# A change to a kernel

A Trainium2 kernel in raw Bass. Each change is traced through the code before it is run; then its result is given, and at the end why.

## The inputs

From the reference program:

~~~python
kernel_name = 'mk_adaln_d1_jaxref_r4_26d60f'
~~~

The reference program's inputs, by name, type and shape:

~~~text
L0_attn_X: float32 [2, 1024, 512]
L0_attn_W_in: float32 [512, 1536]
L0_attn_b_in: float32 [1536]
L0_attn_W_out: float32 [512, 512]
L0_attn_b_out: float32 [512]
L0_attn_gamma: float32 [512]
L0_attn_beta: float32 [512]
L0_ffn_gate_w: float32 [512, 8]
L0_ffn_w_gate: float32 [8, 512, 352]
L0_ffn_w_up: float32 [8, 512, 352]
L0_ffn_w_down: float32 [8, 352, 512]
L0_ffn_sw_gate: float32 [512, 704]
L0_ffn_sw_up: float32 [512, 704]
L0_ffn_sw_down: float32 [704, 512]
L0_c: float32 [2, 512]
L0_wmod: float32 [512, 3072]
~~~

## The kernel

This version passes the check below. Parts that the changes do not touch are left out, as marked.

~~~python
import numpy as np
import concourse.bass as bass
from concourse import mybir
from contextlib import ExitStack
F32, F32R, I32 = mybir.dt.float32, mybir.dt.float32r, mybir.dt.int32
ALU, ACT, AX = mybir.AluOpType, mybir.ActivationFunctionType, mybir.AxisListType
P = 128
B, S, D = 2, 1024, 512
T = B * S
NT = T // P
GT = 4
GN = GT * P
NG = T // GN
DC = D // P
ROT = D // 2
EPS = 1e-5
E, H, HS = 8, 352, 704
SM = [min(P, HS - P * m) for m in range(-(-HS // P))]
RM = [min(P, H - P * m) for m in range(-(-H // P))]
NS, NR = len(SM), len(RM)
CT = 5
CAP = CT * P
# ... lines 23 to 28 stand in the diff
WEIGHTS = ["sa", "ca", "K", "V", "ga", "sb", "cb", "gb", "Q", "O"]
PIECES = [(w, h) for w in WEIGHTS for h in range(2)]
PIECES += [(w, k) for k in range(DC) for w in ("sgate", "sup")]
PIECES += [("sdown", k) for k in range(NS // 2)]
MODS = [w for w in WEIGHTS if w in MOD]
EARLY = 8
SPLITS = [p for p in PIECES if p[0] not in MOD]
def build(nc, X, W_in, b_in, W_out, b_out, gamma, beta, gate_w, w_gate, w_up, w_down,
          sw_gate, sw_up, sw_down, c, wmod, cos_t, sin_t, out):
    def dram(name, shape, dt=F32):
        return nc.dram_tensor(name, shape, dt, kind="Internal").ap()
    mod_d = dram("mod_d", [B, 6 * D])
# ... lines 41 to 47 stand in the diff
        def sem(name):
            return ctx.enter_context(nc.semaphore(name))
        def region(stack):
            return lambda name, shape, dt=F32: stack.enter_context(nc.sbuf_tensor(name, shape, dt))
        sb = region(ctx)
        with ExitStack() as r_phase:
            al = region(r_phase)
            ew0 = al("ew0", [P, 2, EW], F32R)
            ht0 = al("ht0", [P, 2, DC, CAP], F32R)
            picked = al("picked", [P, CT, D])
        with ExitStack() as start:
            al = region(start)
            al("xt_head", [P, NG // 2, 2 * DC * GN])
            early = al("early", [P, EARLY, 2 * D])
        xt = sb("xt", [P, NG, 2, DC, GN], F32R)
        with ExitStack() as a1_phase:
            al = region(a1_phase)
            wkv = al("wkv", [P, 2, 2, DC, D], F32R)
            cos = al("cos", [P, S])
            sin = al("sin", [P, S])
            sq = al("sq", [P, 2, GN])
        with ExitStack() as r_phase:
            ew1 = region(r_phase)("ew1", [P, 2, EW], F32R)
        sgu = sb("sgu", [P, 2, DC, 2 * HS], F32R)
        UP_LAST, UP_COL = HS, HS + SM[-1]
        bc_s = sb("bc_s", [P, B, D])
        bc_c = sb("bc_c", [P, B, D])
        bc_ga = sb("bc_ga", [P, B, D])
        bc_gb = sb("bc_gb", [P, B, D])
        bout, mabs = bc_gb[:, 0, :], bc_gb[0:B, 1, :]
        ident = sb("ident", [P, P])
        ones = sb("ones", [P, P])
        upper = sb("upper", [P, P])
        nhalf = sb("nhalf", [P, 2 * GT])
        cT = sb("cT", [P, DC, B])
        scT = sb("scT", [P, DC, B])
        gb_col = sb("gb_col", [P, 2, DC])
        b_col = sb("b_col", [P, 3, DC])
        a_part = sb("a_part", [P, NG, DC])
        a_col = sb("a_col", [P, B, 2, DC])
        st6 = sb("st6", [P, GT, 6])
        mv = sb("mv", [P, GT, 2])
        ve = sb("ve", [P, GT])
        rs = sb("rs", [P, GT])
        nrm = sb("nrm", [P, GT, 2])
        rnm = sb("rnm", [P, GT, 2])
        wtok = sb("wtok", [P, GT])
        gw = sb("gw", [P, DC, E])
        lg = sb("lg", [P, NT, E])
        cntf = sb("cntf", [P, 2])
        loops = sb("loops", [P, 1], I32)
        gi = sb("gi", [P, 2, CT], I32)
# ... lines 100 to 105 stand in the diff
                al1 = region(a1_phase)
                rows1 = al1("rows1", [P, GT, D])
                rk = al1("rk", [P, 2, GN])
                rv = al1("rv", [P, 2, GN])
            wq = al("wq", [P, 2, DC, D], F32R)
            with ExitStack() as a1_phase:
                al1 = region(a1_phase)
# ... lines 113 to 115 left out
            wo = al("wo", [P, 2, DC, D], F32R)
            with ExitStack() as a1_phase:
                al1 = region(a1_phase)
                atmp = al1("atmp", [P, 2, GN])
                kt = al1("kt", [P, 2, DC, GN])
                v03 = al1("v03", [P, GN])
                mrow = al1("mrow", [B, D])
            qa = al("qa", [P, 2, DC, GN], F32R)
# ... lines 124 to 129 stand in the diff
            with ExitStack() as r_phase:
                al2 = region(r_phase)
                gtR = al2("gtR", [P, 2, NR, CAP], F32R)
                y = al2("y", [P, CT, D])
                gsel = al2("gsel", [P, CT, D])
                ht1 = al2("ht1", [P, 2, DC, CAP], F32R)
            sd = al("sd", [P, 2, NS, D], F32R)
            gtS = al("gtS", [P, 2, NS, GN], F32R)
            xrow = al("xrow", [P, 2, D])
            srow = al("srow", [P, 2, D])
            with ExitStack() as routing:
                al2 = region(routing)
                iota8 = al2("iota8", [P, NT, E])
                sc = al2("sc", [P, NT, E])
                eq = al2("eq", [P, NT, E])
                oh = al2("oh", [P, 2, NT, E])
                both = al2("both", [P, NT, E])
# ... lines 147 to 162 stand in the diff
        a1_rows = (rows, rows1)
        ygate = bc_gb
        bank = [ctx.enter_context(nc.psum_tensor(f"bank{i}", [P, GN], F32)) for i in range(8)]
        T_BANKS, KV_BANKS, NORM_BANK, W_BANK = (0, 1), (2, 3, 4, 5), 6, 7
        GATE_BANKS, UP_BANKS, DOWN_BANKS, RT_BANKS = (2, 4), (3, 5), (6, 7), (0, 1)
        Q_BANKS, Y_BANKS, LG_BANK, FIRST_BANKS = (2, 3, 4), (6, 7, 0, 5), 1, (2, 3, 4, 5)
        def t2_bank(g, k):
            if g == NG - 1:
                return bank[Y_BANKS[k]]
            return bank[Q_BANKS[(DC * (g + 2) + 1 + k) % 3] if k < 2 else Y_BANKS[k]]
        def s_down_bank(t):
            return bank[(6, 7, 0)[t % 3] if t < NT - GT else (6, 7)[t % 2]]
# ... lines 175 to 193 left out
        w_mm, a_done, a_ready = sem("w_mm"), sem("a_done"), sem("a_ready")
        q_mm, qa_hi, qa_lo, y_mm = sem("q_mm"), sem("qa_hi"), sem("qa_lo"), sem("y_mm")
        base_in = [sem(f"base_in{j}") for j in range(GT)]
        x2_ready, h2_half, h2_ready = sem("x2_ready"), sem("h2_half"), sem("h2_ready")
# ... lines 198 to 204 stand in the diff
        slots_ready, loops_ready, cols_ready = sem("slots_ready"), sem("loops_ready"), sem("cols_ready")
        s_gu_mm, s_silu, s_mul, s_hi, s_lo = sem("s_gu_mm"), sem("s_silu"), sem("s_mul"), sem("s_hi"), sem("s_lo")
        s_down_mm, s_row = sem("s_down_mm"), sem("s_row")
        x2_in = [sem(f"x2_in{i}") for i in range(2)]
# ... lines 209 to 211 left out
        gi_ready, si_ready, picked_in = sem("gi_ready"), sem("si_ready"), sem("picked_in")
# ... lines 213 to 235 left out
        def split_views(n, part):
            w, h = PIECES[n]
            src = piece_slot(n)
            if w in ("sgate", "sup"):
                if w == "sgate":
                    return [(sgu[:, part, h, 0:HS], src[:, 0:HS])]
                full = HS - SM[-1]
                return [(sgu[:, part, h, UP_LAST:UP_COL], src[:, full:HS]), (sgu[:, part, h, UP_COL:], src[:, 0:full])]
            if w == "sdown":
                return [(sd[0:SM[m], part, m, :], src[0:SM[m], (m % 2) * D:(m % 2 + 1) * D]) for m in (2 * h, 2 * h + 1)]
            ks = slice(2 * h, 2 * h + 2)
            src = src.rearrange("p (k n) -> p k n", k=2)
            if w == "O":
                return [(wo[:, part, ks, :], src)]
            dst = wq[:, part, ks, :] if w == "Q" else wkv[:, part, w == "V", ks, :]
            return [(dst[:, :, 0:ROT].rearrange("p k (two f) -> p k two f", two=2),
                     src[:, :, 0:ROT].rearrange("p k (f two) -> p k two f", two=2)),
# ... lines 253 to 255 left out
        def _(sp):
            def load_piece(n):
# ... lines 258 to 271 left out
                if w == "sdown":
                    at = 2 * h * P
# ... lines 274 to 277 left out
                    else:
                        sp.dma_start(dst[:, 0, :], sw_down[at:at + P, :]).then_inc(piece_in[n % 2], 16)
                        sp.dma_start(dst[0:SM[-1], 1, :], sw_down[at + P:HS, :]).then_inc(piece_in[n % 2], 16)
# ... lines 281 to 286 left out
                else:
                    col = D * ("Q", "K", "V").index(w) if w in "QKV" else D * MOD.index(w)
# ... lines 289 to 299 left out
            def store_mod(i):
                col = D * MOD.index(MODS[i])
                sp.wait_ge(mod_row, i - 1)
                sp.dma_start(mod_d[:, col:col + D], mrow[:, :]).then_inc(mod_out, 16)
            def spread_mod(i):
                w = MODS[i]
                col = D * MOD.index(w)
# ... lines 307 to 313 left out
                sp.dma_start(dst[:, :, :], mod_d[:, col:col + D].partition_broadcast(P)).then_inc(bc_in[i], 16)
# ... lines 315 to 373 left out
            for g in range(NG):
# ... lines 375 to 380 left out
                for j in range(GT):
# ... lines 382 to 384 left out
                    sp.wait_ge(h2_ready, t + 1)
                    sp.dma_start(tile_rows(h2_d, t), hx[:, j, :]).then_inc(h2_out[j], 16)
                if g == 0:
# ... lines 388 to 395 stand in the diff
                sp.wait_ge(x2_out[t % GT], 16 * (t // GT + 1))
                sp.dma_start(xrow[:, t % 2, :], tile_rows(x2_d, t)).then_inc(x2_in[t % 2], 16)
            def store_s(t):
# ... lines 399 to 402 left out
            def load_expert(w, par, pieces=range(3)):
                e = w % E if isinstance(w, int) else sp.snap(w % E)
                before = None if isinstance(w, int) else [sp.snap(3 * w + q - 1) for q in range(3)]
                for q in pieces:
# ... lines 407 to 411 left out
                    if q < 2:
                        src = (w_gate, w_up)[q][bass.ds(e, 1), :, :].rearrange("e (k p) n -> p (e k) n", p=P)
                        dst = ewst[:, slot, 0:DC * H].rearrange("p (k n) -> p k n", k=DC)
                        sp.dma_start(dst, src).then_inc(ew_in[q], 16)
                    else:
                        full = H // P
                        dst = ewst[:, slot, 0:full * D].rearrange("p (k n) -> p k n", k=full)
                        src = w_down[bass.ds(e, 1), 0:full * P, :].rearrange("e (k p) n -> p (e k) n", p=P)
                        sp.dma_start(dst, src).then_inc(ew_in[q], 16)
                        sp.dma_start(ewst[0:RM[-1], slot, full * D:NR * D],
                                     w_down[bass.ds(e, 1), full * P:H, :].rearrange("e p n -> p (e n)"))\
                            .then_inc(ew_in[q], 16)
            sp.wait_ge(t2_lo, NT)
            sp.wait_ge(lg_mm, NG)
            load_x2(0)
# ... lines 427 to 434 stand in the diff
                    load_expert(0, 0, (2,))
                store_s(t)
            sp.wait_ge(loops_ready, 1)
# ... lines 438 to 442 left out
        def _(pool):
            steps = [0]
            def link(ins):
                steps[0] += 1
                ins.then_inc(pool_step, 1)
                pool.wait_ge(pool_step, steps[0])
            for i, begun in enumerate((added, y_ready, down_mm, r_lo, r_mul)):
# ... lines 450 to 453 left out
            pool.affine_select(out=ident[:, :], in_=ident[:, :], compare_op=ALU.not_equal, fill=1.0,
                               base=0, pattern=[[-1, P]], channel_multiplier=1).then_inc(consts, 1)
            pool.wait_ge(consts, 3)
            pool.affine_select(out=upper[:, :], in_=ones[:, :], compare_op=ALU.is_gt, fill=0.0,
                               base=0, pattern=[[1, P]], channel_multiplier=-1).then_inc(consts, 1)
# ... lines 459 to 463 left out
            def add_bias(g, j):
# ... lines 465 to 467 left out
                pool.tensor_tensor(hb_slot(g, j), hx[:, j, :], bout, ALU.add).then_inc(h_read, 1)
            def finish_base(g, j):
                row = a1_rows[g % 2][:, j, :]
                pool.wait_ge(h_read, GT * g + j + 1)
                link(pool.tensor_tensor(hb_slot(g, j), hb_slot(g, j), bc_ga[:, g // (NG // B), :], ALU.mult))
                pool.tensor_tensor(row, row, hb_slot(g, j), ALU.add).then_inc(base_ready, 1)
# ... lines 474 to 486 left out
            def turn_v(g):
                at = slice((g * GN) % S, (g * GN) % S + GN)
# ... lines 489 to 492 left out
                pool.tensor_tensor(rv[:, 0, :], even, cos[:, at], ALU.mult)
                link(pool.tensor_tensor(rv[:, 1, :], odd, sin[:, at], ALU.mult))
                pool.tensor_tensor(even, even, sin[:, at], ALU.mult)
                link(pool.tensor_tensor(odd, odd, cos[:, at], ALU.mult))
                link(pool.tensor_tensor(odd, even, odd, ALU.add))
                pool.tensor_tensor(even, rv[:, 0, :], rv[:, 1, :], ALU.subtract).then_inc(v_turned, 1)
            def token_weights(g):
# ... lines 500 to 503 left out
                pool.tensor_tensor(wtok[:, :], rnm[:, :, 0], rnm[:, :, 1], ALU.mult).then_inc(w_ready, 1)
            def split_kv_lo(n):
                arrived(pool, n)
                pool.wait_ge(hi_done, SPLITS.index(PIECES[n]) + 1)
                for (dst, src), (hi, _) in zip(split_views(n, 1), split_views(n, 0)):
                    last = pool.tensor_tensor(dst, src, hi.bitcast(F32), ALU.subtract)
# ... lines 510 to 532 left out
            for g in range(NG):
                norm_power(2 * NG + g)
                for j in range(GT):
                    pool.wait_ge(h2_half, GT * g + j + 1)
# ... lines 537 to 554 stand in the diff
                if not isinstance(w, int) or w:
                    pool.wait_ge(rt_mm, CT * w)
                pool.nop(nofuse=True)
                for j in range(CT):
                    pool.indirect_dma_start(out=picked[:, j, :], out_offset=None, in_=h2_d,
# ... lines 560 to 566 stand in the diff
                    pool.nop(nofuse=True)
                    pool.indirect_dma_start(out=out, out_offset=bass.IndirectOffsetOnAxis(ap=si[:, par, j:j + 1], axis=0),
                                            in_=y[:, j, :], in_offset=None, compute_op=ALU.add).then_inc(y_out, 16)
                pool.wait_ge(y_out, 16 * CT * (u + 1))
                pool.nop(nofuse=True).then_inc(added, 1)
            pool.wait_ge(cols_ready, 1)
            pool.wait_ge(s_gu_mm, NS * NG)
            for j in range(GT):
                pool.wait_ge(h2_out[j], 16 * NG)
# ... lines 576 to 587 left out
        def _(act):
# ... lines 589 to 594 left out
            def transposed(g):
                for k in range(DC):
# ... lines 597 to 600 left out
                    src = bank[T_BANKS[k % 2]][:, :]
                    nc.scalar.activation(atmp[:, k % 2, :], src, ACT.Identity,
                                         bias=gb_col[:, 1, k:k + 1], scale=gb_col[:, 0, k:k + 1])
                    nc.scalar.activation(xt[:, g, 0, k, :], src, ACT.Identity, bias=gb_col[:, 1, k:k + 1],
                                         scale=gb_col[:, 0, k:k + 1]).then_inc(t_hi, 1)
            def copy_kv(g, n):
# ... lines 607 to 614 left out
                src = bank[KV_BANKS[n % 4]][:, :]
# ... lines 616 to 640 left out
            def scaled_q(g):
                b = g // 2
                act.wait_ge(a_ready, b + 1)
                for m in range(DC):
# ... lines 645 to 654 left out
                    col = dict(bias=a_col[:, b, 1, m:m + 1], scale=a_col[:, b, 0, m:m + 1])
                    nc.scalar.activation(tmp[:, m, :], src, ACT.Identity, **col)
                    nc.scalar.activation(qa[:, 0, m, :], src, ACT.Identity, **col).then_inc(qa_hi, 1)
            def transposed2(g):
                for k in range(DC):
                    n = DC * g + k
                    act.wait_ge(t2_mm, n + 1)
# ... lines 662 to 665 left out
                    nc.scalar.activation(xt[:, g, 0, k, :], src, ACT.Copy).then_inc(t2_hi, 1)
            def s_silu_of(g, m):
                n = NS * g + m
                r = SM[m]
                act.wait_ge(s_gu_mm, n + 1)
                if n >= 3:
                    act.wait_ge(s_lo, n - 2)
                nc.scalar.activation(gbuf[n % 3][0:r, :], bank[GATE_BANKS[m % 2]][0:r, :], ACT.Silu).then_inc(s_silu, 1)
# ... lines 674 to 692 left out
            def expert_hi(w, par, q):
# ... lines 694 to 696 left out
                if not isinstance(w, int):
                    act.wait_ge(down_mm, CT * (w - 1) + 1)
# ... lines 699 to 705 left out
            def picked_hi(w, par, steps):
                for s in steps:
                    act.wait_ge(rt_mm, CT * w + s + 1)
# ... lines 709 to 714 left out
            def select_gb(u, par, j):
                if j == 0:
                    act.wait_ge(wc_ready, u + 1)
                    act.wait_ge(y_ready, CT * u + 1)
# ... lines 719 to 727 left out
            def r_hi_of(u, par, c):
# ... lines 729 to 731 left out
                if c == 0:
                    act.wait_ge(down_mm, CT * u + 1)
# ... lines 734 to 779 left out
        def _(dve):
            steps = [0]
            def link(ins):
                steps[0] += 1
                ins.then_inc(dve_step, 1)
                dve.wait_ge(dve_step, steps[0])
            def split_lo(n):
# ... lines 787 to 790 left out
                for (dst, src), (hi, _) in zip(split_views(n, 1), his):
                    last = dve.tensor_tensor(dst, src, hi.bitcast(F32), ALU.subtract)
# ... lines 793 to 826 left out
            def first_norm(g):
# ... lines 828 to 838 left out
                for j in range(GT):
                    last = dve.tensor_tensor(hx[:, j, :], hx[:, j, :], bc_c[:, b, :], ALU.mult)
                link(last)
                for j in range(GT):
                    dve.tensor_tensor(hx[:, j, :], hx[:, j, :], bc_s[:, b, :], ALU.add).then_inc(h_ready, 1)
# ... lines 844 to 851 left out
            def transposed_lo(g):
                for k in range(DC):
                    dve.wait_ge(t_hi, DC * g + k + 1)
                    dve.tensor_tensor(xt[:, g, 1, k, :], atmp[:, k % 2, :], xt[:, g, 0, k, :].bitcast(F32),
                                      ALU.subtract).then_inc(t_lo, 1)
            def turn_k(g):
                at = slice((g * GN) % S, (g * GN) % S + GN)
# ... lines 859 to 866 left out
            def product(g, m):
# ... lines 868 to 872 left out
                dve.tensor_tensor(k, k, kv_slot(g, 1, m), ALU.mult).then_inc(prod, 1)
            def sum_products(g):
                dve.wait_ge(w_mm, g + 1)
                dve.wait_ge(prod, DC * (g + 1))
                for m in range(DC):
                    weighted = kv_slot(g, 0, m)
                    dve.tensor_tensor_reduce(out=weighted, in0=weighted,
                                             in1=bank[W_BANK][:, :], scale=1.0, scalar=0.0, op0=ALU.mult,
                                             op1=ALU.add, accum_out=a_part[:, g, m:m + 1]).then_inc(a_done, 1)
            def finish_a(b):
# ... lines 883 to 886 left out
                dve.tensor_tensor(a_col[:, b, 1, :], a_col[:, b, 0, :], b_col[:, 2, :], ALU.mult).then_inc(a_ready, 1)
            def first_vectors(b):
                dve.wait_ge(first_mm, 2 * b + 1)
                dve.tensor_copy(bc_s[:, b, :], bank[FIRST_BANKS[2 * b]][:, :]).then_inc(first_read, 1)
                dve.wait_ge(first_mm, 2 * b + 2)
                dve.tensor_scalar_add(bc_c[:, b, :], bank[FIRST_BANKS[2 * b + 1]][:, :], 1.0).then_inc(first_read, 1)
# ... lines 893 to 902 left out
            for g in range(NG):
# ... lines 904 to 926 left out
                dve.tensor_copy(nrm[:, :, :], bank[NORM_BANK][:, 0:2 * GT].rearrange("p (t k) -> p t k", k=2))\
# ... lines 928 to 934 left out
            def qa_lo_parts(g):
                for m in range(DC):
                    dve.wait_ge(qa_hi, DC * g + m + 1)
                    dve.tensor_tensor(qa[:, 1, m, :], tmp[:, m, :], qa[:, 0, m, :].bitcast(F32), ALU.subtract)\
                        .then_inc(qa_lo, 1)
            def residual(g):
                for j in range(GT):
                    t = GT * g + j
                    dve.wait_ge(y_mm, t + 1)
                    link(dve.tensor_tensor(ygate[:, j % 2, :], bank[Y_BANKS[t % GT]][:, :], bc_ga[:, g // (NG // B), :],
                                           ALU.mult))
                    dve.wait_ge(base_in[j], 16 * (g + 1))
                    dve.tensor_tensor(rows[:, j, :], rows[:, j, :], ygate[:, j % 2, :], ALU.add).then_inc(x2_ready, 1)
                dve.wait_ge(x2_ready, GT * (g + 1))
                statistics(rows)
            def ffn_norm(g):
                dve.wait_ge(rs_ready, 2 * NG + g + 1)
                if g:
                    dve.wait_ge(t2_mm, DC * g)
                    for j in range(GT):
                        dve.wait_ge(h2_out[j], 16 * g)
# ... lines 956 to 958 left out
                for j in range(GT):
                    dve.tensor_tensor(hx[:, j, :], hx[:, j, :], bc_c[:, g // (NG // B), :], ALU.mult)\
                        .then_inc(h2_half, 1)
            def transposed2_lo(g):
                for k in range(DC):
# ... lines 964 to 969 stand in the diff
                dve.wait_ge(s_silu, n + 1)
                up = bank[GATE_BANKS[m % 2]][r:P, :] if r == P // 2 else bank[UP_BANKS[m % 2]][0:r, :]
                dve.tensor_tensor(gbuf[n % 3][0:r, :], gbuf[n % 3][0:r, :], up, ALU.mult)\
                    .then_inc(s_mul, 1)
            def s_lo_of(g, m):
# ... lines 975 to 977 left out
                dve.tensor_tensor(gtS[0:r, 1, m, :], gbuf[n % 3][0:r, :], gtS[0:r, 0, m, :].bitcast(F32), ALU.subtract)\
                    .then_inc(s_lo, 1)
            def shared(g):
                for m in range(NS):
                    if g == 0 and m == 4:
                        transposed2_lo(NG - 1)
                    s_mul_of(g, m)
                    if m:
# ... lines 986 to 991 stand in the diff
                for j in tiles:
                    t = GT * g + j
                    dve.wait_ge(s_down_mm, t + 1)
                    link(dve.tensor_tensor(srow[:, t % 2, :], s_down_bank(t)[:, :], bc_gb[:, b, :], ALU.mult))
                    dve.wait_ge(x2_in[t % 2], 16 * (t // 2 + 1))
                    dve.tensor_tensor(xrow[:, t % 2, :], xrow[:, t % 2, :], srow[:, t % 2, :], ALU.add).then_inc(s_row, 1)
            full_e = [P, NT, E]
            def gate_scores():
                dve.wait_ge(lg_mm, NG)
                link(dve.tensor_copy(lg[:, :, :], bank[LG_BANK][:, 0:NT * E].rearrange("p (t e) -> p t e", e=E)))
                link(dve.tensor_reduce(mx[:, 0, :, 0], lg[:, :, :], AX.X, ALU.max))
                dve.tensor_tensor(sc[:, :, :], lg[:, :, :], mx[:, 0, :, :].to_broadcast(full_e), ALU.subtract)\
                    .then_inc(lg_ready, 1)
            def highest_score():
                dve.wait_ge(exp_ready, 1)
                dve.wait_ge(tab_ready, 1)
                link(dve.tensor_reduce(mx[:, 0, :, 0], sc[:, :, :], AX.X, ALU.add))
                link(dve.reciprocal(mx[:, 1, :, 0], mx[:, 0, :, 0]))
                link(dve.tensor_tensor(sc[:, :, :], sc[:, :, :], mx[:, 1, :, :].to_broadcast(full_e), ALU.mult))
                top(0)
                link(dve.scalar_tensor_tensor(sc[:, :, :], oh[:, 0, :, :], -2.0, sc[:, :, :], ALU.mult, ALU.add))
            def second_score():
                top(1)
                dve.tensor_tensor(both[:, :, :], oh[:, 0, :, :], oh[:, 1, :, :], ALU.add).then_inc(both_ready, 1)
            def top(k):
                link(dve.tensor_reduce(wt[:, k, :, 0], sc[:, :, :], AX.X, ALU.max))
                link(dve.tensor_tensor(eq[:, :, :], sc[:, :, :], wt[:, k, :, :].to_broadcast(full_e), ALU.is_equal))
                link(dve.tensor_tensor(eq[:, :, :], eq[:, :, :], iota8[:, :, :], ALU.mult))
                link(dve.tensor_reduce(ix[:, k, :, 0], eq[:, :, :], AX.X, ALU.min))
                link(dve.tensor_tensor(oh[:, k, :, :], iota8[:, :, :], ix[:, k, :, :].to_broadcast(full_e), ALU.is_equal))
            def slots():
                dve.wait_ge(rank_mm, 1)
                src = bank[LG_BANK][:, NT * E:3 * NT * E].rearrange("p (i t e) -> p i t e", i=2, e=E)
                dve.tensor_copy(within[:, :, :], src[:, 0, :, :])
                link(dve.tensor_copy(upto[:, 0, :, :], src[:, 1, :, :]))
                dve.tensor_copy(upto[:, 1, :, :], upto[:, 0, :, :]).then_inc(rank_read, 1)
                dve.wait_ge(rank_read, 1)
                at, step = 1, 1
                while step < NT:
                    dve.tensor_copy(upto[:, 3 - at, 0:step, :], upto[:, at, 0:step, :])
                    link(dve.tensor_tensor(upto[:, 3 - at, step:NT, :], upto[:, at, step:NT, :],
                                           upto[:, at, 0:NT - step, :], ALU.add))
                    at, step = 3 - at, 2 * step
                link(dve.tensor_reduce(cntf[:, 0:1], upto[:, at, NT - 1, :], AX.X, ALU.max))
                link(dve.tensor_single_scalar(cntf[:, 1:2], cntf[:, 0:1], float(CAP), ALU.is_gt))
                for r in range(2, ROUNDS):
                    link(dve.scalar_tensor_tensor(cntf[:, 1:2], cntf[:, 0:1], float(CAP * r), cntf[:, 1:2], ALU.is_gt, ALU.add))
                link(dve.tensor_scalar(cntf[:, 1:2], cntf[:, 1:2], E / 2, E / 2, ALU.mult, ALU.add))
                dve.tensor_copy(loops[:, :], cntf[:, 1:2]).then_inc(loops_ready, 1)
                link(dve.tensor_tensor(upto[:, 0, :, :], upto[:, at, :, :], upto[:, 0, :, :], ALU.subtract))
                link(dve.tensor_tensor(within[:, :, :], within[:, :, :], upto[:, 0, :, :], ALU.add))
                for k in range(2):
                    link(dve.tensor_tensor(upto[:, 1 + k, :, :], oh[:, k, :, :], within[:, :, :], ALU.mult))
                    link(dve.tensor_reduce(rr[:, k, :, 0], upto[:, 1 + k, :, :], AX.X, ALU.add))
                def flat(a):
                    return a[:, :, :, :].rearrange("p k t o -> p (k t o)")
                link(dve.tensor_single_scalar(flat(rd), flat(rr), float(CAP), ALU.is_ge))
                for r in range(2, ROUNDS):
                    link(dve.scalar_tensor_tensor(flat(rd), flat(rr), float(CAP * r), flat(rd), ALU.is_ge, ALU.add))
                link(dve.scalar_tensor_tensor(flat(rr), flat(rd), -float(CAP), flat(rr), ALU.mult, ALU.add))
                link(dve.tensor_single_scalar(flat(qq), flat(rr), float(P), ALU.is_ge))
                for r in range(2, CT):
                    link(dve.scalar_tensor_tensor(flat(qq), flat(rr), float(P * r), flat(qq), ALU.is_ge, ALU.add))
                link(dve.scalar_tensor_tensor(flat(rr), flat(qq), -float(P), flat(rr), ALU.mult, ALU.add))
# ... lines 1056 to 1070 stand in the diff
                slot = (par + q) % 2
                dve.wait_ge(ew_hi, 3 * w + q + 1)
                parts = [(P, lo, hi, 0)]
                if q == 2:
                    full = H // P * D
                    parts = [(P, lo, lo + full, 0), (RM[-1], lo + full, hi, full)]
                for r, a, z, at in parts:
                    last = dve.tensor_tensor(ew[par][0:r, 1, a:z], ewst[0:r, slot, at:at + z - a],
                                             ew[par][0:r, 0, a:z].bitcast(F32), ALU.subtract)
                last.then_inc(ew_lo, 1)
            def picked_lo(w, par, steps):
                for s in steps:
                    dve.wait_ge(rt_hi, CT * w + s + 1)
                    src = bank[RT_BANKS[(par + s) % 2]][:, :]
                    at = (slice(s, s + 1), slice(0, GN)) if s < DC else (slice(0, DC), slice(GN, CAP))
                    src = src.rearrange("p (k t) -> p k t", k=1 if s < DC else DC)
                    dve.tensor_tensor(ht[par][:, 1, at[0], at[1]], src, ht[par][:, 0, at[0], at[1]].bitcast(F32),
                                      ALU.subtract).then_inc(rt_lo, 1)
            def turn_columns(w, par):
                dve.tensor_copy(wc[:, par, :, :], w01[:, :, bass.ds(w * CT, CT)]).then_inc(wc_ready, 1)
            def select_gb(u, par, j):
                dve.wait_ge(gs_ready, CT * u + j + 1)
                dve.scalar_tensor_tensor(gsel[:, j, :], bc_gb[:, 0, :], wc[:, par, 0, j:j + 1], gsel[:, j, :],
                                         ALU.mult, ALU.add).then_inc(gsel_ready, 1)
            def r_mul_of(u, c):
# ... lines 1096 to 1098 left out
                dve.tensor_tensor(gbuf[c % 3][0:r, 0:HALF], gbuf[c % 3][0:r, 0:HALF], bank[UP_BANKS[c % 2]][0:r, 0:HALF], ALU.mult)\
                    .then_inc(r_mul, 1)
            def r_lo_of(u, c):
                half, m = divmod(c, NR)
                r, at = RM[m], slice(half * HALF, (half + 1) * HALF)
                dve.wait_ge(r_hi, 2 * NR * u + c + 1)
                dve.tensor_tensor(gtR[0:r, 1, m, at], gbuf[c % 3][0:r, 0:HALF], gtR[0:r, 0, m, at].bitcast(F32), ALU.subtract)\
                    .then_inc(r_lo, 1)
            def expert_rows(u, j, par):
                dve.wait_ge(down_mm, CT * u + j + 1 + 1)
                dve.wait_ge(gsel_ready, CT * u + j + 1)
                if j == 0:
                    dve.wait_ge(added, u + 1)
                dve.tensor_tensor(y[:, j, :], bank[DOWN_BANKS[(par + j) % 2]][:, :], gsel[:, j, :], ALU.mult)\
# ... lines 1113 to 1127 left out
            dve.wait_ge(bc_in[5], 16)
            highest_score()
            shared_rows(0)
            second_score()
# ... lines 1132 to 1140 stand in the diff
            expert_lo(0, 0, 2)
            shared_rows(3, (0, 1))
            picked_lo(0, 0, range(CT))
            shared_rows(3, (2, 3))
# ... lines 1145 to 1149 left out
            with dve.Fori(0, n) as i:
                for par in range(2):
# ... lines 1152 to 1167 left out
                    for j in range(CT):
                        expert_rows(u, j, par)
        @block.tensor
        def _(pe):
            def product3(dst, a, b, first, last):
                nc.tensor.matmul(dst, a[0], b[0], start=first, stop=False)
                nc.tensor.matmul(dst, a[0], b[1], start=False, stop=False)
                return nc.tensor.matmul(dst, a[1], b[0], start=False, stop=last)
            def spread_matmul(b, i):
                for h in range(2):
                    n = PIECES.index((MODS[i], h))
                    arrived(pe, n)
                    for k in range(2):
                        last = nc.tensor.matmul(bank[FIRST_BANKS[2 * b + i]][:, :],
# ... lines 1182 to 1239 left out
            def q_matmul(g, chunks=range(DC)):
                for m in chunks:
# ... lines 1242 to 1244 left out
                    for k in range(DC):
                        last = product3(bank[Q_BANKS[n % 3]][:, :], [wq[:, s, k, m * P:(m + 1) * P] for s in range(2)],
                                        [xt[:, g, s, k, :] for s in range(2)], k == 0, k == DC - 1)
# ... lines 1248 to 1278 left out
            def shared_gate_up(g, chunks=range(NS)):
                for m in chunks:
                    n, r = NS * g + m, SM[m]
                    if g == 0:
                        pe.wait_ge(t2_hi, (DC * (NG - 1) - 2 if m == 0 else DC * (NG - 1)) if m < NS - 1 else DC * NG)
                    if n >= 2:
                        pe.wait_ge(s_mul, n - 1)
                    if r == P // 2:
# ... lines 1287 to 1300 stand in the diff
                        for j in (2 * pair, 2 * pair + 1):
                            t = GT * g + j
                            if chunks[0] == 0 and t >= 3:
                                pe.wait_ge(s_row, t - 2 if t < NT - GT else t - 1)
                            for m in chunks:
                                if j == 0 or m == NS - 1:
                                    pe.wait_ge(s_lo, NS * g + m + 1)
                                r = SM[m]
                                last = product3(s_down_bank(t)[:, :],
                                                [gtS[0:r, s, m, j * P:(j + 1) * P] for s in range(2)],
# ... lines 1311 to 1316 stand in the diff
                        pe.wait_ge(picked_in, 16 * CT * (w + 1))
                    if not isinstance(w, int) or s >= 2:
                        pe.wait_ge(rt_lo, CT * w + s - 1)
                    for i in range(DC):
                        j, k = (i, s) if s < DC else (DC, i)
                        last = nc.tensor.transpose(bank[RT_BANKS[(par + s) % 2]][:, i * P:(i + 1) * P],
                                                   picked[:, j, k * P:(k + 1) * P], ident[:, :])
                    last.then_inc(rt_mm, 1)
            def expert_gate_up(u, par):
                for c in range(2 * NR):
                    half, m = divmod(c, NR)
                    r, at = RM[m], slice(half * HALF, (half + 1) * HALF)
                    if c == 0:
                        pe.wait_ge(rt_lo, CT * u + CT)
                        pe.wait_ge(ew_lo, 3 * u + 2)
                    pe.wait_ge(r_mul, 2 * NR * u + max(c - 1, 0) + 1)
                    for i, to in enumerate((GATE_BANKS, UP_BANKS)):
                        for k in range(DC):
                            col = (i * DC + k) * H + m * P
                            last = product3(bank[to[c % 2]][0:r, 0:HALF], [ew[par][:, s, col:col + r] for s in range(2)],
                                            [ht[par][:, s, k, at] for s in range(2)], k == 0, k == DC - 1)
                    last.then_inc(gu_mm, 1)
                    turn_rows(u + 1, 1 - par, ROWS_AT[c])
            def expert_down(u, par):
                pe.wait_ge(ew_lo, 3 * u + 3)
                for j in range(CT):
# ... lines 1343 to 1346 left out
                    pe.wait_ge(y_ready, CT * u + max(j - 1, 0) + 1)
                    for m in range(NR):
                        r, col = RM[m], 2 * DC * H + m * D
                        last = product3(bank[DOWN_BANKS[(par + j) % 2]][:, :],
                                        [gtR[0:r, s, m, j * P:(j + 1) * P] for s in range(2)],
                                        [ew[par][0:r, s, col:col + D] for s in range(2)], m == 0, m == NR - 1)
                    last.then_inc(down_mm, 1)
            def y_matmul(g):
                for pair in range(GT // 2):
                    for chunks in (range(DC - 1), range(DC - 1, DC)):
                        for j in (2 * pair, 2 * pair + 1):
# ... lines 1358 to 1369 left out
            def transposes2(g):
                pe.wait_ge(h2_ready, GT * (g + 1))
                for k in range(DC):
# ... lines 1373 to 1381 left out
                    last.then_inc(t2_mm, 1)
            def gate_logits(g):
                pe.wait_ge(t2_hi, DC * (g + 1))
                for j in range(GT):
                    t = GT * g + j
                    for k in range(DC):
                        last = nc.tensor.matmul(bank[LG_BANK][:, t * E:(t + 1) * E], tmp[:, k, j * P:(j + 1) * P],
# ... lines 1389 to 1408 left out
            for g in range(NG):
# ... lines 1410 to 1413 left out
                if g == 1:
                    pe.wait_ge(both_ready, 1)
                    for i, lhs in enumerate((upper, ones)):
                        last = nc.tensor.matmul(bank[LG_BANK][:, (1 + i) * NT * E:(2 + i) * NT * E], lhs[:, :],
                                                both[:, :, :].rearrange("p t e -> p (t e)"), start=True, stop=True)
                    last.then_inc(rank_mm, 1)
# ... lines 1420 to 1426 stand in the diff
            n = nc.tensor.value_load(loops[0:1, 0:1], min_val=E // 2, max_val=ROUNDS * E // 2)
            with pe.Fori(0, n) as i:
                for par in range(2):
# ... lines 1430 to 1435 left out
def rotary_tables():
    inv = np.float32(1.0) / np.float32(10000.0) ** (np.arange(0, ROT, 2, dtype=np.float32) / np.float32(ROT))
    angle = (np.arange(S, dtype=np.float32)[:, None] * inv[None, :].astype(np.float32)).T
    return np.ascontiguousarray(np.cos(angle)), np.ascontiguousarray(np.sin(angle))
def kernel(**inputs):
# ... lines 1441 to 1448 left out
    for name in _INS:
        a = np.asarray(inputs[name])
        give("in_" + name, a.reshape(T, D) if name == 'L0_attn_X' else a)
    for name, a in zip(("cos_table", "sin_table"), rotary_tables()):
        give(name, a)
    args.append(nc.dram_tensor("out_rows", (T + CAP, D), F32, kind="ExternalOutput").ap())
    build(nc, *args)
    r = run(nc, [arrays], core_ids=[0])
    return r.results[0]["out_rows"][:T].reshape(B, S, D)
~~~

## The check

Each version is built for the chip and then run in the instruction-level simulator with its race detector on. The run must end, and the outputs must be finite and agree with the reference within bounds. A version can fail by a data race, a semaphore race, a deadlock, NaN or inf, wrong values, a read of memory that it has not written, or a refusal by the build. The simulator fills memory that was never written with NaN and refuses most reads of bytes that still belong to an earlier tile. The race detector takes semaphore waits and drains, with what follows from them, as order. Queue order serves between TensorE's matmuls and transposes, except in the row-tile case below; on another engine it does not order a compute instruction's write after an earlier compute instruction's read, whatever the distance. It also counts as data races, when nothing orders them, two engines on one PSUM bank and 32-partition quadrant, reads included; two matmuls from different row tiles of one tiling mode into one bank and quadrant; and two Pool instructions in which different Q7 cores both read or both write the same 16 partitions, the cores being counted from each operand's start partition. A wait on an engine's compute instruction covers its earlier compute instructions. Most reads of SBUF or PSUM bytes last written under another tensor's name are refused, padding included.

## Change 1, to the kernel above

~~~diff
--- before.py
+++ after.py
@@ -23,6 +23,8 @@
 ROUNDS = -(-T // CAP)
 COLS = ROUNDS * E * CT
 TCOLS = COLS + 2 * CT
+PAIRS = 2 * NT
+HOTS = 3
 HALF = CAP // 2
 EW = 2 * DC * H + NR * D
 MOD = ["sa", "ca", "ga", "sb", "cb", "gb"]
@@ -41,7 +43,6 @@
     base_d = dram("base_d", [T, D])
     x2_d = dram("x2_d", [T, D])
     h2_d = dram("h2_d", [T, D])
-    slot_d = dram("slot_d", [P * COLS, 2], I32)
     ctx = ExitStack()
     with ctx:
         ctx.enter_context(nc.allow_non_contiguous_dma(reason="vectors of a few hundred values"))
@@ -100,6 +101,11 @@
         si = sb("si", [P, 2, CT], I32)
         wc = sb("wc", [P, 2, 2, CT])
         begin = sb("begin", [P, 5])
+        wt = sb("wt", [P, 2, NT, 1])
+        rr = sb("rr", [P, 2, NT, 1])
+        sl = sb("sl", [P, 2, NT, 1])
+        wt_hi = sb("wt_hi", [P, 2, NT, 1], F32R)
+        wt_lo = sb("wt_lo", [P, 2, NT, 1])
         with ExitStack() as a_phase:
             al = region(a_phase)
             with ExitStack() as a1_phase:
@@ -124,6 +130,12 @@
             tmp = al("tmp", [P, DC, GN])
             stage = al("stage", [P, 2, 2 * D])
             rows = al("rows", [P, GT, D])
+            with ExitStack() as one_hot_phase:
+                al2 = region(one_hot_phase)
+                hot_row = al2("hot_row", [P, HOTS, P], F32R)
+                hot_col = al2("hot_col", [P, HOTS, 3, COLS], F32R)
+                iota_c = al2("iota_c", [P, COLS])
+                id1 = al2("id1", [P, NT])
             hx = al("hx", [P, GT, D])
         with ExitStack() as s_phase:
             al = region(s_phase)
@@ -147,16 +159,12 @@
                 within = al2("within", [P, NT, E])
                 upto = al2("upto", [P, 3, NT, E])
                 mx = al2("mx", [P, 2, NT, 1])
-                wt = al2("wt", [P, 2, NT, 1])
                 ix = al2("ix", [P, 2, NT, 1])
-                rr = al2("rr", [P, 2, NT, 1])
                 rd = al2("rd", [P, 2, NT, 1])
                 qq = al2("qq", [P, 2, NT, 1])
-                sl = al2("sl", [P, 2, NT, 1])
-                sidx = al2("sidx", [P, 2 * NT], I32)
-                rec = al2("rec", [P, 2, NT, 2], I32)
             ewst = al("ewst", [P, 2, NR * D])
-            tab = al("tab", [P, TCOLS, 2], I32)
+            tab = al("tab", [P, TCOLS], I32)
+            idf = al("idf", [P, TCOLS])
             w01 = al("w01", [P, 2, TCOLS])
             gidx = al("gidx", [P, TCOLS], I32)
         gbuf = [a[:, 0, :] for a in (bc_s, bc_c, bc_ga)]
@@ -198,7 +206,7 @@
         x2_out = [sem(f"x2_out{j}") for j in range(GT)]
         h2_out = [sem(f"h2_out{j}") for j in range(GT)]
         t2_mm, t2_hi, t2_lo, lg_mm = sem("t2_mm"), sem("t2_hi"), sem("t2_lo"), sem("lg_mm")
-        slot0_out, slot_out, tab_in = sem("slot0_out"), sem("slot_out"), sem("tab_in")
+        hot_ready, hot_mm = sem("hot_ready"), sem("hot_mm")
         pad_in, tab_ready = sem("pad_in"), sem("tab_ready")
         lg_ready, exp_ready = sem("lg_ready"), sem("exp_ready")
         both_ready, rank_mm, rank_read = sem("both_ready"), sem("rank_mm"), sem("rank_read")
@@ -388,8 +396,6 @@
                     sp.dma_start(out[T:T + CAP, :], X[0:CAP, :]).then_inc(pad_in, 16)
             load_piece(30)
             spread_mod(5)
-            sp.wait_ge(tab_ready, 1)
-            sp.dma_start(slot_d.rearrange("(p c) two -> p c two", p=P), tab[:, 0:COLS, :]).then_inc(slot0_out, 16)
             def load_x2(t):
                 if t >= 2:
                     sp.wait_ge(s_out[t % 2], 16 * (t // 2))
@@ -427,8 +433,7 @@
             load_x2(1)
             for t in range(NT):
                 if t == 2 * GT:
-                    sp.wait_ge(slot_out, 16 * 2 * NT)
-                    sp.dma_start(tab[:, 0:COLS, :], slot_d.rearrange("(p c) two -> p c two", p=P)).then_inc(tab_in, 16)
+                    sp.wait_ge(slots_ready, 1)
                     sp.wait_ge(lo_done, len(SPLITS))
                     load_expert(0, 0, (0, 1))
                 if t == 3 * GT:
@@ -537,18 +542,17 @@
                     pool.tensor_tensor(hx[:, j, :], hx[:, j, :], bc_s[:, g // 2, :], ALU.add).then_inc(h2_ready, 1)
             for j in range(GT):
                 pool.wait_ge(x2_out[j], 16 * NG)
+                pool.wait_ge(h2_out[j], 16 * NG)
+            pool.wait_ge(t2_mm, NT)
             pool.wait_ge(lo_done, len(SPLITS))
-            pool.iota(tab[:, :, 0], pattern=[[0, TCOLS // CT], [P, CT]], base=T, channel_multiplier=1)
-            pool.memset(tab[:, :, 1], 0)
-            pool.iota(rec[:, :, :, 0], pattern=[[0, 2], [P, NT]], base=0, channel_multiplier=1)
+            pool.iota(tab[:, :], pattern=[[0, TCOLS // CT], [P, CT]], base=T + 1, channel_multiplier=1)
+            pool.iota(iota_c[:, :], pattern=[[1, COLS]], base=0, channel_multiplier=0,
+                      allow_small_or_imprecise_dtypes=True)
+            pool.iota(id1[:, :], pattern=[[P, NT]], base=1, channel_multiplier=1,
+                      allow_small_or_imprecise_dtypes=True)
             pool.iota(iota8[:, :, :], pattern=[[0, NT], [1, E]], base=-E, channel_multiplier=0,
                       allow_small_or_imprecise_dtypes=True)
             pool.drain().then_inc(tab_ready, 1)
-            pool.wait_ge(slots_ready, 1)
-            pool.wait_ge(slot0_out, 16)
-            for n in range(2 * NT):
-                pool.indirect_dma_start(out=slot_d, out_offset=bass.IndirectOffsetOnAxis(ap=sidx[:, n:n + 1], axis=0),
-                                        in_=rec[:, n // NT, n % NT, :], in_offset=None).then_inc(slot_out, 16)
             def gather(w, par):
                 pool.tensor_copy(gi[:, par, :], gidx[:, bass.ds(w * CT, CT)]).then_inc(gi_ready, 1)
                 pool.wait_ge(gi_ready, w + 1)
@@ -560,7 +564,7 @@
                                             in_offset=bass.IndirectOffsetOnAxis(ap=gi[:, par, j:j + 1], axis=0))\
                         .then_inc(picked_in, 16)
             def scatter(u, par):
-                pool.tensor_copy(si[:, par, :], tab[:, bass.ds(u * CT, CT), 0]).then_inc(si_ready, 1)
+                pool.tensor_copy(si[:, par, :], tab[:, bass.ds(u * CT, CT)]).then_inc(si_ready, 1)
                 pool.wait_ge(si_ready, u + 1)
                 for j in range(CT):
                     pool.wait_ge(y_ready, CT * u + j + 1 + 1)
@@ -964,6 +968,18 @@
                     dve.wait_ge(t2_hi, DC * g + k + 1)
                     dve.tensor_tensor(xt[:, g, 1, k, :], tmp[:, k, :], xt[:, g, 0, k, :].bitcast(F32),
                                       ALU.subtract).then_inc(t2_lo, 1)
+            def one_hots(first, n):
+                for i in range(first, min(first + n, PAIRS)):
+                    k, t, at = i // NT, i % NT, i % HOTS
+                    if i >= HOTS:
+                        dve.wait_ge(hot_mm, i - HOTS + 1)
+                    col = sl[:, k, t, :]
+                    dve.tensor_scalar(hot_row[:, at, :], iota_c[:, 0:P], rr[:, k, t, :], None, ALU.is_equal)
+                    dve.tensor_scalar(hot_col[:, at, 0, :], iota_c[:, :], col, id1[:, t:t + 1], ALU.is_equal, ALU.mult)
+                    dve.tensor_scalar(hot_col[:, at, 1, :], iota_c[:, :], col, wt_hi[:, k, t, :].bitcast(F32),
+                                      ALU.is_equal, ALU.mult)
+                    dve.tensor_scalar(hot_col[:, at, 2, :], iota_c[:, :], col, wt_lo[:, k, t, :],
+                                      ALU.is_equal, ALU.mult).then_inc(hot_ready, 1)
             def s_mul_of(g, m):
                 n = NS * g + m
                 r = SM[m]
@@ -986,6 +1002,12 @@
                         s_lo_of(g, m - 1)
                     if g == 0 and m >= 3:
                         split_lo(25 + m)
+                    if g == 2:
+                        one_hots(HOTS * (m + 1), HOTS)
+                    if g == 3 and m < 2:
+                        one_hots(HOTS * (9 + m), HOTS)
+                    if g == 3 and m == 2:
+                        columns()
                 s_lo_of(g, NS - 1)
             def shared_rows(g, tiles=range(GT)):
                 b = g // (NG // B)
@@ -1056,15 +1078,26 @@
                 link(dve.tensor_scalar(flat(sl), flat(ix), float(CT), float(E * CT), ALU.mult, ALU.add))
                 link(dve.scalar_tensor_tensor(flat(sl), flat(rd), float(E * CT), flat(sl), ALU.mult, ALU.add))
                 link(dve.tensor_tensor(flat(sl), flat(sl), flat(qq), ALU.add))
-                link(dve.scalar_tensor_tensor(flat(sl), flat(rr), float(COLS), flat(sl), ALU.mult, ALU.add))
-                link(dve.tensor_copy(sidx[:, :], flat(sl)))
-                dve.tensor_copy(rec[:, :, :, :].bitcast(F32)[:, :, :, 1], wt[:, :, :, 0]).then_inc(slots_ready, 1)
+                link(dve.tensor_copy(flat(wt_hi), flat(wt)))
+                dve.tensor_tensor(flat(wt_lo), flat(wt), flat(wt_hi).bitcast(F32), ALU.subtract).then_inc(slots_ready, 1)
+                dve.wait_ge(slots_ready, 1)
             def columns():
-                dve.wait_ge(tab_in, 16)
-                bits = tab[:, :, :].bitcast(F32)[:, :, 1]
-                dve.tensor_scalar_min(gidx[:, :], tab[:, :, 0], T - 1)
-                dve.scalar_tensor_tensor(w01[:, 0, :], tab[:, :, 0], float(S), bits, ALU.is_lt, ALU.mult)
-                link(dve.scalar_tensor_tensor(w01[:, 1, :], tab[:, :, 0], float(S), bits, ALU.is_ge, ALU.mult))
+                dve.wait_ge(hot_mm, PAIRS)
+                src = bank[LG_BANK][:, 0:3 * COLS].rearrange("p (i c) -> p i c", i=3)
+                at, more = slice(0, COLS), slice(COLS, TCOLS)
+                wf = w01[:, 1, at]
+                dve.tensor_copy(idf[:, more], tab[:, more])
+                dve.memset(w01[:, :, more], 0.0)
+                dve.tensor_copy(wf, src[:, 1, :])
+                link(dve.tensor_copy(idf[:, at], src[:, 0, :]))
+                link(dve.tensor_tensor(wf, wf, src[:, 2, :], ALU.add))
+                link(dve.scalar_tensor_tensor(w01[:, 0, at], idf[:, at], 0.0, tab[:, at], ALU.is_equal, ALU.mult))
+                link(dve.tensor_tensor(idf[:, at], idf[:, at], w01[:, 0, at], ALU.add))
+                link(dve.tensor_scalar_add(idf[:, :], idf[:, :], -1.0))
+                dve.tensor_copy(tab[:, at], idf[:, at])
+                dve.tensor_scalar_min(gidx[:, :], idf[:, :], float(T - 1))
+                link(dve.scalar_tensor_tensor(w01[:, 0, at], idf[:, at], float(S), wf, ALU.is_lt, ALU.mult))
+                link(dve.scalar_tensor_tensor(wf, idf[:, at], float(S), wf, ALU.is_ge, ALU.mult))
                 dve.drain().then_inc(cols_ready, 1)
             def expert_lo(w, par, q):
                 lo, hi = EW_PART[q]
@@ -1132,9 +1165,12 @@
             shared(1)
             slots()
             shared_rows(1)
+            one_hots(0, HOTS)
             shared(2)
-            shared_rows(2)
-            columns()
+            shared_rows(2, (0, 1))
+            one_hots(HOTS * 7, HOTS)
+            shared_rows(2, (2, 3))
+            one_hots(HOTS * 8, HOTS)
             expert_lo(0, 0, 0)
             expert_lo(0, 0, 1)
             shared(3)
@@ -1287,14 +1323,23 @@
                         for k in range(DC):
                             last = product3(bank[GATE_BANKS[m % 2]][:, :], [sgu[:, s, k, m * P:UP_COL] for s in range(2)],
                                             [xt[:, g, s, k, :] for s in range(2)], k == 0, k == DC - 1)
-                        last.then_inc(s_gu_mm, 1)
-                        continue
-                    for i, to in enumerate((GATE_BANKS, UP_BANKS)):
-                        for k in range(DC):
-                            last = product3(bank[to[m % 2]][0:r, :], [sgu[:, s, k, i * UP_COL + m * P:i * UP_COL + m * P + r]
-                                                                for s in range(2)],
-                                            [xt[:, g, s, k, :] for s in range(2)], k == 0, k == DC - 1)
+                    else:
+                        for i, to in enumerate((GATE_BANKS, UP_BANKS)):
+                            for k in range(DC):
+                                last = product3(bank[to[m % 2]][0:r, :],
+                                                [sgu[:, s, k, i * UP_COL + m * P:i * UP_COL + m * P + r] for s in range(2)],
+                                                [xt[:, g, s, k, :] for s in range(2)], k == 0, k == DC - 1)
                     last.then_inc(s_gu_mm, 1)
+                    if g == 2:
+                        slot_sums(m)
+                    if g == 3 and m < 3:
+                        slot_sums(8 + m)
+            def slot_sums(part):
+                for i in range(HOTS * part, min(HOTS * (part + 1), PAIRS)):
+                    pe.wait_ge(hot_ready, i + 1)
+                    nc.tensor.matmul(bank[LG_BANK][:, 0:3 * COLS], hot_row[:, i % HOTS, :],
+                                     hot_col[:, i % HOTS, :, :].rearrange("p i c -> p (i c)"),
+                                     start=i == 0, stop=i == PAIRS - 1).then_inc(hot_mm, 1)
             def shared_down(g, pairs=range(GT // 2)):
                 for pair in pairs:
                     for chunks in (range(NS - 1), range(NS - 1, NS)):
@@ -1311,6 +1356,8 @@
                                                 [sd[0:r, s, m, :] for s in range(2)], m == 0, m == NS - 1)
                             if chunks[0]:
                                 last.then_inc(s_down_mm, 1)
+                    if g == 2:
+                        slot_sums(6 + pair)
             def turn_rows(w, par, steps):
                 for s in steps:
                     if s == 0:
@@ -1420,7 +1467,7 @@
                 if g + 1 < NG:
                     shared_down(g)
             shared_down(NG - 1, (0,))
-            pe.wait_ge(rank_read, 1)
+            pe.wait_ge(cols_ready, 1)
             turn_rows(0, 0, range(CT))
             shared_down(NG - 1, (1,))
             pe.wait_ge(loops_ready, 1)
~~~

### Trace

1. The diff, in order.
 - Constants PAIRS=32 and HOTS=3 are added.
 - DRAM `slot_d` is gone.
 - wt, rr, sl become persistent; wt_hi and wt_lo are new.
 - hot_row, hot_col, iota_c and id1 are laid over hx.
 - sidx and rec are removed; tab loses a dimension; idf is added.
 - Semaphores slot0_out, slot_out and tab_in go; hot_ready and hot_mm come.
 - SP drops both slot_d transfers and waits on slots_ready.
 - Pool waits on h2_out and t2_mm, runs new iotas, and loses the scatter.
 - DVE gains `one_hots` and a rewritten `columns`, with new call places.
 - PE gains `slot_sums` into bank 1.
 - PE's `rank_read` wait becomes `cols_ready`.

2. Space, in bytes. COLS=4·8·5=160 and TCOLS=170.
 - xt takes 65536, sgu 45056 and the four bc tensors 16384; ident, ones and upper take 1536. Running sum: 128512.
 - The small tensors nhalf to begin, rounded to 32 each, add 1568, giving 130080. The five new ones add 5·128=640, giving 130720.
 - a_phase: wq, wo and qa are 3·16384; tmp, stage, rows and hx are 4·8192; total 81920.
 - The peak is 212640 against about 212,800 (about 208 KiB). It fits by about 200 bytes under 32-byte rounding, less tightly without rounding. The exact limit and rounding remain a small doubt.

3. Overlays.
 - one_hot: hot_row 1536 + hot_col 5760 + iota_c 640 + id1 64 = 8000, inside hx's 8192, at offsets 73728 to 81728 of the phase.
 - s_phase: sd and gtS 49152, xrow and srow 8192, ewst 12288, then tab, idf, w01 and gidx about 3488, ending at 73120.
 - Does idf or gidx reach hot_row? 73120 is below 73728, so no. r_phase ends at 56320.

4. Who still uses hx when Pool writes iota_c?
 - The h2 stores read it: `pool.wait_ge(h2_out[j], 16 * NG)` covers them.
 - PE transposes read it: `t2_mm` counts DC per group, 4·4=16=NT, so `pool.wait_ge(t2_mm, NT)` is the last.
 - DVE's multiply is covered by Pool's h2_half waits.
 - DVE writes hot_row and hot_col after `tab_ready`, which Pool raises by a drain after all these waits.
 - Can that wait stall? DVE waits for lg_mm in `gate_scores` before it needs tab_ready, and the logits already need t2_hi of every group. No cycle arises.

5. ewst covers the routing temporaries.
 - SP now waits for `slots_ready` before `load_expert`. That increment sits on the last op of `slots`.
 - Values read later (rr, sl, wt_hi, wt_lo) lie outside the region. The remaining ix, rd, qq, oh and upto have no later reader.
 - PE's read of `both` reaches DVE through rank_mm, and iota8's write through tab_ready.

6. Counting the producers and consumers.
 - PE: shared_gate_up(2) gives parts 0 to 5 (i=0..17), shared_down(2) gives 6 and 7 (18..23), and shared_gate_up(3) gives 8, 9 and 10 (24..31).
 - DVE: 0..2 before shared(2); 3..20 inside it; 21..23 between rows; 24..26 after; 27..29 and 30..31 at m=0 and 1 of shared(3). All 32 appear once, in order, on both sides.

7. Does the ring of three deadlock?
 - First trip: PE part 0 needs hot_ready 1..3, already given. DVE i=3 needs hot_mm 1.
 - Middle: at m=5, i=18..20 need hot_mm 16..18, given by part 5. PE reaches that part because its chunk needs only s_mul 16 and hot_ready 16..18, from m=4.
 - Down: pair 0 needs s_row up to 7; part 6 needs hot_ready 21, given at m=5. DVE i=21..23 need hot_mm 19..21 from part 6, which precedes pair 1. Rows 8 and 9 need only pair 0.
 - Pair 1, t=11, needs s_row 9, from row 8. Part 7 needs hot_ready 24. DVE i=24..26 need hot_mm 24.
 - End: part 10 needs hot_ready 32 from m=1, while its chunk n=20 needs s_mul 19. `columns` at m=2 waits for hot_mm 32.
 - PE waits on cols_ready only after shared_down(3,(0,)), whose last s_lo values (21 to 24) DVE gives after `columns`. PE lines 1410 to 1413 are unseen; the printed shared_down call at the loop end supports the order used.

8. Slot reuse. Slot i%3 is rewritten after `hot_mm >= i-2`, so matmul i-3 is complete. hot_ready sits on the fourth DVE op and a wait on it covers the three before. All 480 columns and 128 hot_row entries are written before each read.

9. Bank 1.
 - The group writes 480 fp32, under 512, with `start=i == 0`. The PSUM page of the Trainium skill says start clears the bank's bits over the written quadrants, and later matmuls add; no other group opens in bank 1 meanwhile.
 - DVE's rank read precedes hot_ready 1. DVE's read in `columns` follows hot_mm 32, and PE's next use of bank 1, turn_rows, follows cols_ready. Gate, up and down banks are 2 to 7 and 0.

10. Values.
 - The product gives sum over p of [rr=m]·[sl=c]·value; sl is no longer combined with rr·COLS, so it is the column and rr the row. Each filled slot has one token.
 - id1=128t+p+1 is at most 2048, eleven significant bits or a power of two. Is that safe in F32R? The kernel's own hi/lo splits rely on a short but wider-than-bf16 form; the Trainium skill does not give the width. Weights go as hi plus lo.
 - Empty: 0 plus tab, minus 1, gives T+p+128j, up to 2687, inside T+CAP=2688.
 - tab[more] keeps the extra 1, but scatter's u stays below 32, so columns stay below 160; gidx there is clamped and w01 is zero.

11. Inside `columns`, each dependent pair has a `link` between: PSUM copies, wf sum, marker, add, minus 1. The last read of idf and the tab and gidx writes are covered by later links and the drain. Overwriting w01[0] follows a linked read. Each op has at most one PSUM input. Mixed int32 and fp32 operands are legal in these copies and arithmetic ops on VectorE, which computes them in fp32. The [P,1] scalars share fp32.
 - `wt_hi` is written by a linked copy before the subtraction, and `dve.wait_ge(slots_ready, 1)` makes wt_lo visible.

12. Pool's `gather` and `scatter` still follow `cols_ready`. SP's dropped tab_ready wait guarded only the slot_d store; x2 loads keep their t2_lo, lg_mm and x2_out waits.

13. Forecast: no fault stands. The riskiest access is DVE's refill of hot_col against PE's reads, closed by `dve.wait_ge(hot_mm, i - HOTS + 1)`. The thin space margin and the F32R width for token numbers remain as doubts. A pass is expected.

Verdict before the run: it passes the check (chance of passing: 84 in 100).

### Result

The version passed the check. It also gave the right result on a Trainium2 chip.

## Why change 1 passed

A near version deadlocked:

~~~text
DeadlockException: Deadlock detected!
simulate(): machine quiescent with 52 timeline(s) still parked — deadlock:
  core 0 I-1502: parked on SemWait { wait: SyncWait { sync_type: semaphore, id: 203, ant_name: Some("s_gu_mm"), wait_mode: sem_ge_imm, wait_value: Some(19), wait_reg: None }, receive_overhead_ns: 4 }
  core 0 I-2758: parked on SemWait { wait: SyncWait { sync_type: semaphore, id: 192, ant_name: Some("hot_mm"), wait_mode: sem_ge_imm, wait_value: Some(16), wait_reg: None }, receive_overhead_ns: 7 }
[cut]
~~~

From that version to this one:

~~~diff
--- before.py
+++ after.py
@@ -1324,14 +1324,15 @@
                             last = product3(bank[GATE_BANKS[m % 2]][:, :], [sgu[:, s, k, m * P:UP_COL] for s in range(2)],
                                             [xt[:, g, s, k, :] for s in range(2)], k == 0, k == DC - 1)
-                        last.then_inc(s_gu_mm, 1)
-                        continue
-                    for i, to in enumerate((GATE_BANKS, UP_BANKS)):
-                        for k in range(DC):
-                            last = product3(bank[to[m % 2]][0:r, :], [sgu[:, s, k, i * UP_COL + m * P:i * UP_COL + m * P + r]
-                                                                for s in range(2)],
-                                            [xt[:, g, s, k, :] for s in range(2)], k == 0, k == DC - 1)
+                    else:
+                        for i, to in enumerate((GATE_BANKS, UP_BANKS)):
+                            for k in range(DC):
+                                last = product3(bank[to[m % 2]][0:r, :],
+                                                [sgu[:, s, k, i * UP_COL + m * P:i * UP_COL + m * P + r] for s in range(2)],
+                                                [xt[:, g, s, k, :] for s in range(2)], k == 0, k == DC - 1)
                     last.then_inc(s_gu_mm, 1)
-                    if g >= 2:
-                        slot_sums(m if g == 2 else 8 + m)
+                    if g == 2:
+                        slot_sums(m)
+                    if g == 3 and m < 3:
+                        slot_sums(8 + m)
             def slot_sums(part):
                 for i in range(HOTS * part, min(HOTS * (part + 1), PAIRS)):
~~~

`SM` ends in 704 − 640 = 64 = `P // 2`, so the chunk m = 5 of each group takes the special branch of `shared_gate_up`. The easiest break was that `slot_sums` is called below that branch. This version turns the second path into `else:`, so `last.then_inc(s_gu_mm, 1)` and `slot_sums(m)` run for m = 5 too, and part 5 issues i = 15..17 and brings `hot_mm` to 18. DVE's `one_hots` at g = 2, m = 5 starts with i = 18 and waits for `hot_mm` 18 − 3 + 1 = 16.

The near version kept `continue`, which skipped part 5. `hot_mm` stopped at 15, and the message shows a wait for 16. DVE reaches `s_lo_of(g, NS - 1)` only after that wait. PE's `shared_down(2)` needs `s_lo` 18 for m = 5, so PE likely parked there, short of part 6. The parked `s_gu_mm` 19 matches ScalarE's `s_silu_of(3, 0)`, n = 18, likely a downstream wait. The rule comes from the code: a semaphore wait needs its increment to be reachable.

The other edit, `m < 3`, is inert: parts 11 and 12 give empty ranges, as `PAIRS` is 32. The near version on a chip: not run.

The trace in hindsight. Step 7 decided it: part 5 gives `hot_mm` 16..18 before DVE's i = 18..20 need it. Recounted, that holds, as do the 32 pairs in step 6. Neither step quoted the `else:` that lets the 64-row chunk reach `slot_sums`, so the real risk was counted but its line was not named; step 13 named the refill wait instead.

Step 7 rested on left-out lines of the PE loop for the order of calls, and said so. The pass settles the space doubt of step 2 (212640 of about 212,800 by its count). The simulator and chip results settle, for the check's inputs, the F32R doubt of step 10.

To carry over. When new matmuls with their own semaphore are hung at the end of a chunk loop, check that every special-size branch, here the one for `r == P // 2`, still reaches the added call, and compare the last chunk's count with the first wait that needs it.
